# A change to a kernel

A Trainium2 kernel in raw Bass. Each change is traced through the code before it is run; then its result is given, and at the end why.

## The inputs

The reference program's inputs, by name, type and shape:

~~~text
x: float32 [4, 256, 64, 64]
L0_conv_qkv_w: float32 [768, 256, 1, 1]
L0_conv_qkv_g: float32 [768]
L0_conv_qkv_b: float32 [768]
L0_conv_qkv_m: float32 [768]
L0_conv_qkv_v: float32 [768]
L0_conv_proj_w: float32 [256, 256, 1, 1]
L0_conv_proj_g: float32 [256]
L0_conv_proj_b: float32 [256]
L0_conv_proj_m: float32 [256]
L0_conv_proj_v: float32 [256]
L0_conv_pe_w: float32 [256, 1, 7, 7]
L0_conv_pe_g: float32 [256]
L0_conv_pe_b: float32 [256]
L0_conv_pe_m: float32 [256]
L0_conv_pe_v: float32 [256]
L1_conv_w_off: float32 [27, 256, 3, 3]
L1_conv_b_off: float32 [27]
L1_conv_w_dcn: float32 [256, 256, 3, 3]
L1_conv_b_dcn: float32 [256]
~~~

## The kernel

This version passes the check below. Parts that the changes do not touch are left out, as marked.

~~~python
import numpy as np
import concourse.bass as bass
from concourse import mybir
from contextlib import ExitStack
F32 = mybir.dt.float32
F16 = mybir.dt.float16
I32 = mybir.dt.int32
ALU = mybir.AluOpType
ACT = mybir.ActivationFunctionType
AX = mybir.AxisListType
B, C, H, W = 4, 256, 64, 64
P = 128
KC = C // P
AREA = 4
NA = B * AREA
AN = H * W // AREA
HEADS, HD = 8, C // 8
HG, HQ = 2, 4
NT = AN // P
CH = AN // 512
GN_EPS, BN_EPS = 1e-5, 1e-5
SCALE = float(HD) ** -0.5
KS7 = 7
MS = 32.0
PAIRS = H // 2
TAPS = 9
GH, GW = H + 3, W + 4
REC = 2 * C
TE = 5
TCH = 8
UNITS = TAPS * 4
GROUPS = B * H * W // 512
RING = 6
QB, KB, PEB, PJB = 0, 2, 4, 6
class Chain:
    def __init__(self, eng, sem, base=0):
        self.eng, self.sem, self.base, self.n = eng, sem, base, 0
    def did(self, ins):
        ins.then_inc(self.sem, 1)
        self.n += 1
        return self.n
    def wait(self, n=None):
        self.eng.wait_ge(self.sem, self.base + (self.n if n is None else n))
    def step(self, ins):
        self.did(ins)
        self.wait()
def build(nc, xa, consts, bn, vbn, wq, wv, wp, toe, woff, boff, basep, wd, bd, out):
    top = ExitStack()
    with top:
        def sb(ctx, name, shape, dt=F32):
            return ctx.enter_context(nc.sbuf_tensor(name, shape, dt))
        def pb(ctx, name, shape, dt=F32):
            return ctx.enter_context(nc.psum_tensor(name, shape, dt))
        def sem(name):
            return top.enter_context(nc.semaphore(name))
        s_gate = sem("s_pool_gate")
        ya_d = nc.dram_tensor("attn_out", (NA, P, KC, AN), F32).ap()
        v_d = nc.dram_tensor("v_pixel_major", (NA, P, NT, C), F32).ap()
        x1_d = nc.dram_tensor("x_after_layer0", (NA, P, KC, AN), F32).ap()
        rec_d = nc.dram_tensor("reciprocals", (HQ, AN), F32).ap()
        tab = nc.dram_tensor("gather_table", (B * GH * GW, REC), F32).ap()
# ... lines 62 to 93 left out
        with ExitStack() as st:
# ... lines 95 to 104 left out
            with nc.Block() as block:
                @block.sync
                def _(sp):
                    sp.dma_start(cst[:, :, :], consts).then_inc(s_cst, 16)
                    sp.dma_start(bns[:, :, :], bn).then_inc(s_cst, 16)
                    with sp.Fori(0, NA // 2) as i:
                        for h in range(2):
                            sp.wait_ge(s_used, i * 2 + h + 1)
                            sp.dma_start(xs[:, h, :, :], xa[bass.ds(i * 2 + h, 1)].rearrange(
                                "a p k n -> p (a k) n")).then_inc(s_x[h], 16)
                @block.vector
                def _(dve):
# ... lines 117 to 121 left out
                    dve.wait_ge(s_cst, 32)
                    dve.tensor_scalar(bns[:, 3, :], bns[:, 3, :], BN_EPS, None, ALU.add).then_inc(s_bv, 1)
                    dve.wait_ge(s_bs, 1)
                    ch.step(dve.reciprocal(bsh[:, :], bsc[:, :]))
# ... lines 126 to 130 left out
                    ch.wait()
                    first = ch.n
                    STEPS = AREA * KC * CH + KC
                    with dve.Fori(0, B) as b:
                        lp = Chain(dve, s_ch, b * STEPS + first)
                        for a in range(AREA):
                            dve.wait_ge(s_x[a % 2], b * 32 + (a // 2 + 1) * 16)
# ... lines 138 to 148 left out
                        dve.wait_ge(s_agg, b + 1)
                    ch2 = Chain(dve, s_ch, first + B * STEPS)
                    groupnorm_table(dve, ch2, s_mom, s_avg, s_var, s_std, pst[:, :])
                @block.scalar
                def _(act):
                    act.wait_ge(s_bv, 1)
                    act.activation(bsc[:, :], bns[:, 3, :], ACT.Sqrt).then_inc(s_bs, 1)
                    act.wait_ge(s_var, 1)
                    act.activation(rst[:, :, :], rst[:, :, :], ACT.Sqrt, bias=epst[:, :]).then_inc(s_std, 1)
                @block.tensor
                def _(pe):
                    pe.wait_ge(s_cst, 32)
                    pe.wait_ge(s_mom, 1)
                    pe.matmul(pst[:, :], gavg, mom[:, :, :, :].rearrange("p b k s -> p (b k s)"),
                              start=True, stop=True).then_inc(s_avg, 1)
        with ExitStack() as st:
# ... lines 165 to 196 left out
            s_xin, s_cur, s_xn = sem("s_xin"), sem("s_cur"), sem("s_xn")
            s_qk, s_qke = sem("s_qk"), sem("s_qk_evac")
            s_v = sem("s_v")
            s_hl = sem("s_hilo")
            s_stk = [sem("s_stacked0"), sem("s_stacked1")]
            s_mm = sem("s_max_scores")
            s_mf = sem("s_max_taken")
            s_ve, s_tt = sem("s_v_evac"), sem("s_max_transpose_read")
            s_nm, s_mt, s_ms = sem("s_nm"), sem("s_max_transposed"), sem("s_max_split")
            s_mrow = [sem("s_maxrow0"), sem("s_maxrow1")]
            s_s, s_e, s_pv = sem("s_scores"), sem("s_exp"), sem("s_pv")
            s_fin, s_yo = sem("s_acc_copied"), sem("s_yo")
            s_out, s_vout = sem("s_att_out"), sem("s_v_out")
            s_pn, s_dv = sem("s_pool_norm"), sem("s_dve_chain2")
            s_pa, s_da = sem("s_added_by_pool"), sem("s_added_by_dve")
            s_den, s_dn, s_rc = sem("s_den"), sem("s_den_copied"), sem("s_recip")
            s_fold, s_rs, s_rl = sem("s_den_folded"), sem("s_recip_stored"), sem("s_recip_loaded")
            s_vs = sem("s_vstd")
            QKN = 2 * CH
            MXN = HQ * NT * CH
            EXN = NT * HQ * CH
            V_AT = (1, 5)
            DSLOT = 6
            RSLOT = DSLOT + 4
            YSLOT = RSLOT + 5
            QK_AT = ((DSLOT + 2, DSLOT + 6), (0, 4))
            M_END = NT * HQ - 4
            SLOTS = NT * HQ
            HP = HQ - 1
            ADDS = NT - 1
            STK = 16 * 6 * HQ
            E0 = 1024
            def mcount(j, g, n):
                return j * (HG * MXN) + (g * MXN + n)
            def qcount(j, g, n):
                return j * (HG * 2 * QKN) + (g * 2 * QKN + 2 * n)
            def share(slot, first, last, n):
                if not first <= slot < last:
                    return range(0)
                k = last - first
                return range(n * (slot - first) // k, n * (slot - first + 1) // k)
            def over_areas(eng, body):
                body(0, 0, True, False)
                with eng.Fori(1, NA - 2, 2) as i:
                    body(i, 1, False, False)
                    body(i + 1, 0, False, False)
                body(NA - 1, 1, False, True)
            with nc.Block() as block:
                @block.sync
                def _(sp):
# ... lines 247 to 249 left out
                    def load_x(j):
                        src = xa[j:j + 1] if isinstance(j, int) else xa[bass.ds(j, 1)]
                        sp.dma_start(xin[:, :, :], src.rearrange("a p k n -> p (a k) n")).then_inc(s_xin, 16)
                    def stack(j, odd, g):
                        sp.wait_ge(s_hl, j * 4 + (2 * g + 2))
                        for h in range(HQ):
                            rows = slice(HD * h, HD * h + HD)
                            for dst, r, src, t in ((qs2, 0, qkh, 0), (qs2, 1, qkl, 0), (qs2, 2, qkh, 0),
                                                   (ks2, 0, qkh, 1), (ks2, 1, qkh, 1), (ks2, 2, qkl, 1)):
                                sp.dma_start(dst[HD * r:HD * r + HD, odd, g, h, :], src[rows, t, :]
                                             ).then_inc(s_stk[g], 16)
                    def max_rows(j, odd, g):
                        sp.wait_ge(s_ms, j * (2 * HG) + (2 * g + 2))
                        for r, src in ((96, mhi), (97, mlo)):
                            sp.dma_start(qs2[r:r + 1, odd, g, :, :].rearrange("o h n -> o (h n)"),
                                         src[:, g, :]).then_inc(s_mrow[g], 16)
                    def store(dst, j, src, done):
                        to = dst[j:j + 1] if isinstance(j, int) else dst[bass.ds(j, 1)]
                        sp.dma_start(to.rearrange("a p t c -> p (a t) c"), src).then_inc(done, 16)
                    def fold_den(i, g):
                        sp.wait_ge(s_dn, i * (HG * CH) + (g + 1) * CH)
                        for h in range(HQ):
                            sp.dma_start(fold[HD * h:HD * h + HD, :], dnm[HD * h:HD * h + 1, :]).then_inc(s_fold, 16)
                    def spread_recip(i, g):
                        sp.wait_ge(s_rc, i * HG + (g + 1))
                        sp.dma_start(rec_d.rearrange("h (p n) -> (h p) n", p=HD), fold[:, :]).then_inc(s_rs, 16)
                        sp.wait_ge(s_rs, i * (HG * 16) + (g + 1) * 16)
                        for h in range(HQ):
                            sp.dma_start(dnm[HD * h:HD * h + HD, :], rec_d[h:h + 1, :].broadcast_to([HD, AN])
                                         ).then_inc(s_rl, 16)
                    yo_all = yo[:, :, :, :].rearrange("p g c n -> p g (c n)")
                    def body(i, odd, first, last):
                        if not last:
                            sp.wait_ge(s_xn, i + 1)
                            load_x(i + 1)
                        sp.wait_ge(s_ve, i * NT + NT)
                        store(v_d, i, vt[:, :, :], s_vout)
                        if not first:
                            fold_den(i - 1, 1)
                            spread_recip(i - 1, 1)
                        if not last:
                            stack(i + 1, 1 - odd, 0)
                        if not first:
                            sp.wait_ge(s_yo, i * (HG * CH))
                            store(ya_d, i - 1, yo_all, s_out)
                        max_rows(i, odd, 1)
                        fold_den(i, 0)
                        spread_recip(i, 0)
                        if not last:
                            stack(i + 1, 1 - odd, 1)
                            max_rows(i + 1, 1 - odd, 0)
                    load_x(0)
                    stack(0, 0, 0)
                    stack(0, 0, 1)
                    max_rows(0, 0, 0)
                    over_areas(sp, body)
                    fold_den(NA - 1, 1)
                    spread_recip(NA - 1, 1)
                    sp.wait_ge(s_yo, NA * HG * CH)
                    store(ya_d, NA - 1, yo_all, s_out)
                    sp.wait_ge(s_out, 16 * NA)
                    sp.wait_ge(s_vout, 16 * NA)
                @block.gpsimd
                def _(gp):
                    gp.memset(ones[:, :], 1.0).then_inc(s_ready, 1)
                    def normalise(j):
                        src = gn[:, j:j + 1, :] if isinstance(j, int) else gn[:, bass.ds(j, 1), :]
                        gp.tensor_copy(cur[:, :], src.rearrange("p a s -> p (a s)")).then_inc(s_cur, 1)
                        gp.wait_ge(s_cur, j + 1)
                        gp.wait_ge(s_xin, j * 16 + 16)
                        gp.sem_inc(s_gate, 1)
                        for k in range(KC):
                            gp.tensor_scalar(xn[:, k, :], xin[:, k, :], cur[:, 2 * k:2 * k + 1],
                                             cur[:, 2 * k + 1:2 * k + 2], ALU.mult, ALU.add).then_inc(s_pn, 1)
                        gp.wait_ge(s_pn, j * KC + KC)
                        gp.sem_inc(s_xn, 1)
                    def split(j, g):
                        gp.wait_ge(s_qke, qcount(j, g, QKN))
                        if g:
                            gp.wait_ge(s_stk[0], j * STK + STK)
                        elif not isinstance(j, int) or j:
                            gp.wait_ge(s_stk[1], j * STK)
                        gp.sem_inc(s_gate, 1)
                        for t in range(2):
                            gp.tensor_tensor(qkl[:, t, :], qkf[:, t, :], qkh[:, t, :], ALU.subtract).then_inc(s_hl, 1)
                    def add(i, g, m, h):
                        gp.wait_ge(s_e, i * (HG * EXN) + (E0 + g * EXN + (m * HQ + h + 1) * CH))
                        if m == 1:
                            gp.wait_ge(s_den, i * HG + g)
                        else:
                            gp.wait_ge(s_pa, i * (HG * ADDS * HP) + (g * ADDS * HP + (m - 2) * HP + h + 1))
                        gp.sem_inc(s_gate, 1)
                        gp.tensor_tensor(psum[:, g, h, :], pr[:, 0, h, :] if m == 1 else psum[:, g, h, :],
                                         pr[:, m % 2, h, :], ALU.add).then_inc(s_pa, 1)
                    def body(i, odd, first, last):
                        for g in range(HG):
                            if not last:
                                if g == 0:
                                    gp.wait_ge(s_v, i * NT + NT)
                                    gp.sem_inc(s_gate, 1)
                                    normalise(i + 1)
                                else:
                                    split(i + 1, 1)
                            for m in range(1, NT):
                                for h in range(HP):
                                    add(i, g, m, h)
                                if m == 3 and g == 0 and not last:
                                    split(i + 1, 0)
                    normalise(0)
                    split(0, 0)
                    split(0, 1)
                    over_areas(gp, body)
                @block.scalar
                def _(act):
                    act.sem_inc(s_e, E0)
                    act.wait_ge(s_vs, 1)
                    act.activation(vsc[:, :], vrow[:, 3, :], ACT.Sqrt).then_inc(s_vs, 1)
                    def qk_evac(j, g, n):
                        t, c = n // CH, n % CH
                        act.wait_ge(s_qk, j * (2 * QKN) + (g * QKN + n + 1))
                        if n == 0 and (g or not isinstance(j, int) or j):
                            act.wait_ge(s_hl, j * 4 + 2 * g)
                            act.wait_ge(s_stk[1 - g], j * STK + g * STK)
                        col = (QB, KB)[t] + g
                        for dst in (qkf, qkh):
                            act.activation(dst[:, t, c * 512:(c + 1) * 512], wring[(n + g) % 2][:, :],
                                           ACT.Identity, bias=bsh[:, col:col + 1], scale=bsc[:, col:col + 1]
                                           ).then_inc(s_qke, 1)
                    def copy_num(i, g):
                        act.wait_ge(s_pv, i * (HG * NT) + ((g + 1) * NT + 1))
                        act.wait_ge(s_yo, i * (HG * CH) + g * CH)
                        for c in range(CH):
                            act.copy(num[:, c, :], acc[:, c, :]).then_inc(s_fin, 1)
                    def copy_den(i, g):
                        act.wait_ge(s_den, i * HG + (g + 2))
                        act.wait_ge(s_yo, i * (HG * CH) + g * CH)
                        for c in range(CH):
                            act.copy(dnm[:, c * 512:(c + 1) * 512], wring[(c + 1 - g) % 2][:, :]).then_inc(s_dn, 1)
                    def added(i, g, m, h):
                        done = m - 2 if m > 3 else (-1, 0, 1, 1)[m]
                        if h < HP:
                            act.wait_ge(s_pa, i * (HG * ADDS * HP) + (g * ADDS * HP + (done - 1) * HP + h + 1))
                        else:
                            act.wait_ge(s_da, i * (HG * ADDS) + (g * ADDS + done))
                    def body(i, odd, first, last):
                        for g in range(HG):
                            for m in range(NT):
                                act.wait_ge(s_pv, i * (HG * NT) + (g * NT + m))
                                for h in range(HQ):
                                    slot = m * HQ + h
                                    if not (first and g == 0 and m < 2):
                                        added(i, g, m, h)
                                    for c in range(CH):
                                        n = slot * CH + c
                                        act.wait_ge(s_s, i * (HG * EXN) + (g * EXN + n + 1))
                                        act.activation(pr[:, m % 2, h, c * 512:(c + 1) * 512], ering[n % 2][:, :],
                                                       ACT.Exp).then_inc(s_e, 1)
                                    if slot in (HQ, DSLOT + 1) and not (first and g == 0):
                                        before = (i, 0) if g else (i - 1, 1)
                                        (copy_num if slot == HQ else copy_den)(*before)
                                    if not last:
                                        for n in share(slot, *QK_AT[g], QKN):
                                            qk_evac(i + 1, g, n)
                    for g in range(HG):
                        for n in range(QKN):
                            qk_evac(0, g, n)
                    over_areas(act, body)
                    copy_num(NA - 1, 1)
                    copy_den(NA - 1, 1)
                @block.vector
                def _(dve):
                    ch = Chain(dve, s_dv)
                    ch.did(dve.memset(ks2[96:98, :, :, :, :], MS))
                    dve.wait_ge(s_w, 48)
                    dve.tensor_scalar(vrow[:, 3, :], vrow[:, 3, :], BN_EPS, None, ALU.add).then_inc(s_vs, 1)
                    dve.wait_ge(s_vs, 2)
                    ch.step(dve.reciprocal(vsh[:, :], vsc[:, :]))
# ... lines 427 to 433 left out
                    def max_chunk(j, g, n):
                        dve.wait_ge(s_mm, mcount(j, g, n + 1))
                        dve.tensor_reduce(nmx[:, g, n // CH, n % CH:n % CH + 1], mring[n % 2][:, :],
                                          AX.X, ALU.max, negate=True).then_inc(s_mf, 1)
                    def max_all(j, g):
                        dve.wait_ge(s_mf, mcount(j, g, MXN))
                        dve.tensor_reduce(nm[:, g, :], nmx[:, g, :, :], AX.X, ALU.min).then_inc(s_nm, 1)
                    def max_parts(j, g):
                        dve.wait_ge(s_mt, j * HG + (g + 1))
                        dve.tensor_scalar(mrow[:, g, :], wring[1 - g][0:HQ * NT, 0:P], 1.0 / MS, None,
                                          ALU.mult).then_inc(s_tt, 1)
                        dve.wait_ge(s_tt, j * HG + (g + 1))
                        dve.wait_ge(s_mrow[g], j * 32)
                        dve.tensor_copy(mhi[:, g, :], mrow[:, g, :]).then_inc(s_ms, 1)
                        dve.wait_ge(s_ms, j * (2 * HG) + (2 * g + 1))
                        dve.tensor_tensor(mlo[:, g, :], mrow[:, g, :], mhi[:, g, :], ALU.subtract).then_inc(s_ms, 1)
                    def add(i, g, m):
                        h = HQ - 1
                        dve.wait_ge(s_e, i * (HG * EXN) + (E0 + g * EXN + (m * HQ + h + 1) * CH))
                        if m == 1:
                            dve.wait_ge(s_den, i * HG + g)
                        else:
                            dve.wait_ge(s_da, i * (HG * ADDS) + (g * ADDS + m - 1))
                        dve.tensor_tensor(psum[:, g, h, :], pr[:, 0, h, :] if m == 1 else psum[:, g, h, :],
                                          pr[:, m % 2, h, :], ALU.add).then_inc(s_da, 1)
                    def recip(i, g):
                        dve.wait_ge(s_fold, i * (HG * 16 * HQ) + (g + 1) * 16 * HQ)
                        dve.reciprocal(fold[:, :], fold[:, :]).then_inc(s_rc, 1)
                    def divide(i, g):
                        dve.wait_ge(s_fin, i * (HG * CH) + (g + 1) * CH)
                        dve.wait_ge(s_rl, i * (HG * 16 * HQ) + (g + 1) * 16 * HQ)
                        if g == 0:
                            dve.wait_ge(s_out, i * 16)
                        for c in range(CH):
                            dve.tensor_tensor(yo[:, g, c, :], num[:, c, :], dnm[:, c * 512:(c + 1) * 512], ALU.mult
                                              ).then_inc(s_yo, 1)
                    def body(i, odd, first, last):
                        for g in range(HG):
                            before = (i, 0) if g else (i - 1, 1)
                            for slot in range(SLOTS):
                                if not (g and last):
                                    for n in share(slot, 0, M_END, MXN):
                                        max_chunk(i + g, 1 - g, n)
                                    if slot == M_END - 1:
                                        max_all(i + g, 1 - g)
                                    if slot == M_END + 1:
                                        max_parts(i + g, 1 - g)
                                if g == 0:
                                    if slot == V_AT[0]:
                                        dve.wait_ge(s_vout, i * 16)
                                    for t in share(slot, *V_AT, NT):
                                        dve.wait_ge(s_v, i * NT + (t + 1))
                                        if not first:
                                            dve.wait_ge(s_pv, i * (HG * NT) + (t - NT + 2))
                                        dve.tensor_tensor(vt[:, t, :], wring[t % 2][:, 0:C], vsh[:, :], ALU.add
                                                          ).then_inc(s_ve, 1)
                                if not (first and g == 0):
                                    if slot == RSLOT:
                                        recip(*before)
                                    if slot == YSLOT:
                                        divide(*before)
                                if slot % HQ == 0 and slot // HQ >= 2:
                                    add(i, g, slot // HQ - 1)
                            add(i, g, NT - 1)
                    for n in range(MXN):
                        max_chunk(0, 0, n)
                    max_all(0, 0)
                    max_parts(0, 0)
                    over_areas(dve, body)
                    recip(NA - 1, 1)
                    divide(NA - 1, 1)
                @block.tensor
                def _(pe):
                    pe.wait_ge(s_ready, 2)
                    pe.sem_inc(s_pv, 1)
                    pe.sem_inc(s_den, 1)
                    def qk_tile(j, g, n):
                        t, c = n // CH, n % CH
                        if g == 0 and n == 0:
                            pe.wait_ge(s_xn, j + 1)
                        if n >= 2:
                            pe.wait_ge(s_qke, qcount(j, g, n - 1))
                        elif g:
                            pe.wait_ge(s_qke, qcount(j, 1, 0))
                            if n == 1 and (not isinstance(j, int) or j):
                                pe.wait_ge(s_tt, j * HG)
                        elif not isinstance(j, int) or j > 1:
                            pe.wait_ge(s_dn, j * (HG * CH) + (n - 1 - HG * CH))
                        for k in range(KC):
                            mm = pe.matmul(wring[(n + g) % 2][:, :], wqk[:, k, 2 * g + t, :],
                                           xn[:, k, c * 512:(c + 1) * 512], start=k == 0, stop=k == KC - 1)
                        mm.then_inc(s_qk, 1)
                    def v_tile(i, t, first):
                        if t >= 2:
                            pe.wait_ge(s_ve, i * NT + (t - 1))
                        elif t == 1:
                            pe.wait_ge(s_tt, i * HG + 1)
                        elif not first:
                            pe.wait_ge(s_dn, i * (HG * CH) - CH)
                        for k in range(KC):
                            mm = pe.matmul(wring[t % 2][:, 0:C], xn[:, k, t * P:(t + 1) * P], wvs[:, k, :],
                                           start=k == 0, stop=k == KC - 1)
                        mm.then_inc(s_v, 1)
                    def max_unit(j, odd, g, n):
                        h, t, c = n // (NT * CH), n // CH % NT, n % CH
                        if n == 0:
                            pe.wait_ge(s_stk[g], j * STK + STK)
                        if n >= 2 or g or not isinstance(j, int) or j:
                            pe.wait_ge(s_mf, mcount(j, g, n - 1))
                        pe.matmul(mring[n % 2][:, :], qs2[0:96, odd, g, h, t * P:(t + 1) * P],
                                  ks2[0:96, odd, g, h, c * 512:(c + 1) * 512], start=True, stop=True).then_inc(s_mm, 1)
                    def max_transpose(j, g, last):
                        pe.wait_ge(s_nm, j * HG + (g + 1))
                        if g and not last:
                            pe.wait_ge(s_qke, qcount(j + 1, 0, 3))
                        elif isinstance(j, int) and j == 0:
                            pe.wait_ge(s_qke, qcount(0, 1, QKN))
                        else:
                            pe.wait_ge(s_dn, j * (HG * CH) - (HG * CH - 1 if g == 0 else 1))
                        pe.transpose(wring[1 - g][0:HQ * NT, 0:P], nm[:, g, :], ident).then_inc(s_mt, 1)
                    def scores(i, odd, g, n):
                        m, h, c = n // (HQ * CH), n // CH % HQ, n % CH
                        if n == 0:
                            pe.wait_ge(s_mrow[g], i * 32 + 32)
                        pe.wait_ge(s_e, i * (HG * EXN) + (E0 + g * EXN + n - 1))
                        pe.matmul(ering[n % 2][:, :], ks2[:, odd, g, h, m * P:(m + 1) * P],
                                  qs2[:, odd, g, h, c * 512:(c + 1) * 512], start=True, stop=True).then_inc(s_s, 1)
                    def weigh(i, g, m, c):
                        if c == 0:
                            pe.wait_ge(s_e, i * (HG * EXN) + (E0 + g * EXN + (m + 1) * HQ * CH))
                            if m == 0 and g == 0:
                                pe.wait_ge(s_ve, i * NT + NT)
                        if m == 0 and (g or not isinstance(i, int) or i):
                            pe.wait_ge(s_fin, i * (HG * CH) + (g * CH + c + 1 - CH))
                        for h in range(HQ):
                            mm = pe.matmul(acc[HD * h:HD * h + HD, c, :], vt[:, m, P * g + HD * h:P * g + HD * h + HD],
                                           pr[:, m % 2, h, c * 512:(c + 1) * 512],
                                           start=m == 0, stop=m == NT - 1, tile_position=(0, HD * h))
                        if c == CH - 1:
                            mm.then_inc(s_pv, 1)
                    def denominators(i, g, last):
                        pe.wait_ge(s_pa, i * (HG * ADDS * HP) + (g + 1) * ADDS * HP)
                        pe.wait_ge(s_da, i * (HG * ADDS) + (g + 1) * ADDS)
                        for c in range(CH):
                            if last:
                                if g == 0 and c:
                                    pe.wait_ge(s_tt, i * HG + 2)
                                else:
                                    pe.wait_ge(s_dn, i * (HG * CH) + g * CH)
                            elif g:
                                pe.wait_ge(s_ve, i * NT + (2 * NT - 1 + c))
                            else:
                                pe.wait_ge(s_qke, qcount(i + 1, 1, 3 + c))
                            for h in range(HQ):
                                mm = pe.matmul(wring[(c + 1 - g) % 2][HD * h:HD * h + HD, :], ones[:, :],
                                               psum[:, g, h, c * 512:(c + 1) * 512],
                                               start=True, stop=True, tile_position=(0, HD * h))
                        mm.then_inc(s_den, 1)
                    def body(i, odd, first, last):
                        for g in range(HG):
                            before = (i, 0) if g else (i - 1, 1)
                            for slot in range(SLOTS):
                                m, h = slot // HQ, slot % HQ
                                units = list(() if g and last else share(slot, 0, M_END, MXN))
                                for c in range(CH):
                                    scores(i, odd, g, slot * CH + c)
                                    if c < len(units):
                                        max_unit(i + g, odd if g == 0 else 1 - odd, 1 - g, units[c])
                                if g == 0:
                                    for t in share(slot, *V_AT, NT):
                                        v_tile(i, t, first)
                                if not (first and g == 0):
                                    if slot == DSLOT:
                                        denominators(*before, g and last)
                                if not last:
                                    for n in share(slot, *QK_AT[g], QKN):
                                        qk_tile(i + 1, g, n)
                                if h % 2:
                                    if m:
                                        weigh(i, g, m - 1, h // 2)
                                    elif not (first and g == 0):
                                        weigh(*before, NT - 1, h // 2)
                                for n in units[CH:]:
                                    max_unit(i + g, odd if g == 0 else 1 - odd, 1 - g, n)
                                if slot == M_END and not (g and last):
                                    max_transpose(i + g, 1 - g, last)
                    for g in range(HG):
                        for n in range(QKN):
                            qk_tile(0, g, n)
                    for n in range(MXN):
                        max_unit(0, 0, 0, n)
# ... lines 625 to 632 left out
        with ExitStack() as st:
# ... lines 634 to 639 left out
            QUADS = 2 * TCH // 4
            with nc.Block() as block:
                @block.sync
                def _(sp):
                    for b in range(B):
                        sp.dma_start(va[:, b, :, :].rearrange("p (a t) c -> p a t c", a=AREA),
                                     v_d[b * AREA:(b + 1) * AREA].rearrange("a p t c -> p a t c")).then_inc(s_va, 16)
                    with sp.Fori(0, C // (2 * TCH)) as i:
                        for n in range(2):
                            sp.wait_ge(s_tp, i * QUADS + (n + 1) * QUADS // 2)
                            for r in range(2):
                                row = i * (2 * TCH * TE) + (r * C + n * TCH) * TE
                                src = bass.AP(toe.tensor, row * (2 * P), [[2, W], [2 * P, TCH * TE], [1, P]])
                                sp.dma_start(tb[n][W * r:W * r + W, :, :, :].rearrange("p c e w -> p (c e) w"),
                                             src).then_inc(s_t[n], 16)
                @block.tensor
                def _(pe):
                    pe.wait_ge(s_va, 16 * B)
                    pe.sem_inc(s_tp, QUADS)
                    with pe.Fori(0, C // (2 * TCH)) as i:
                        for q in range(QUADS):
# ... lines 661 to 664 left out
                            for c4 in range(4):
                                c = q * 4 + c4
                                for n, j in enumerate((0, -1, 1, -2, 2)):
                                    lo, hi = max(0, -j), PAIRS - max(0, j)
                                    mm = pe.matmul(
                                        pc[q][:, c4, :, lo:hi],
# ... lines 671 to 675 left out
                def _(gp):
                    gp.wait_ge(s_va, 16 * B)
                    with gp.Fori(0, C // (2 * TCH)) as i:
                        for n in range(2):
                            gp.wait_ge(s_tp, i * QUADS + (n + 1) * QUADS // 2)
                            gp.sem_inc(s_gate, 1)
                            gp.tensor_copy(vc[:, n, :, :, :].rearrange("p c b q -> p (b q) c"),
                                           va[:, :, :, bass.ds(i * (2 * TCH) + n * TCH, TCH)].rearrange(
                                               "p b q c -> p (b q) c")).then_inc(s_vc, 1)
                def evac(eng, copy, odd):
                    with eng.Fori(0, C // (2 * TCH)) as i:
                        for q in range(odd, QUADS, 2):
                            eng.wait_ge(s_tp, i * QUADS + QUADS + q + 1)
                            eng.wait_ge(s_te, i * QUADS + q + 4)
                            copy(va[:, :, :, bass.ds(i * (2 * TCH) + q * 4, 4)].rearrange("p b q c -> p (b q) c"),
                                 pc[q][:, :, :, :].rearrange("p c b q -> p (b q) c")).then_inc(s_te, 1)
                @block.vector
                def _(dve):
                    dve.sem_inc(s_te, 4)
                    evac(dve, dve.tensor_copy, 0)
                @block.scalar
                def _(act):
                    evac(act, act.copy, 1)
        with ExitStack() as st:
# ... lines 700 to 716 left out
            NTL = KC * CH
            with nc.Block() as block:
                @block.sync
                def _(sp):
                    sp.dma_start(wpj[:, :, :, :], wp).then_inc(s_w, 16)
                    with sp.Fori(0, NA) as i:
                        sp.wait_ge(s_x1, i * NTL + 1)
                        sp.dma_start(ya[:, :, :], ya_d[bass.ds(i, 1)].rearrange("a p k n -> p (a k) n")
                                     ).then_inc(s_in, 16)
                        sp.dma_start(xr[:, :, :], xa[bass.ds(i, 1)].rearrange("a p k n -> p (a k) n")
                                     ).then_inc(s_in, 16)
                        sp.wait_ge(s_x1, i * NTL + NTL + 1)
                        sp.dma_start(x1_d[bass.ds(i, 1)].rearrange("a p k n -> p (a k) n"), x1[:, :, :]
                                     ).then_inc(s_x1o, 16)
                    sp.wait_ge(s_x1o, 16 * NA)
                @block.gpsimd
                def _(gp):
                    gp.sem_inc(s_x1, 1)
                    vtile = va[:, :, :, :].rearrange("p b q c -> p (b q) c")
                    with gp.Fori(0, NA) as i:
                        gp.wait_ge(s_tr, i * NTL)
                        gp.sem_inc(s_gate, 1)
                        gp.tensor_copy(pin[:, :, :], vtile[:, bass.ds(i * NT, NT), :]).then_inc(s_pin, 1)
# ... lines 740 to 783 left out
                def _(dve):
                    with dve.Fori(0, NA) as i:
                        dve.wait_ge(s_in, i * 32 + 32)
                        dve.wait_ge(s_pj, i * NTL)
                        for n in range(NTL):
                            k, c = n // CH, n % CH
                            sl = slice(c * 512, (c + 1) * 512)
                            dve.wait_ge(s_pes, i * NTL + n + 1)
                            dve.tensor_tensor(y[:, k, sl], pes[:, k, sl], ya[:, k, sl], ALU.add).then_inc(s_y, 1)
                        dve.wait_ge(s_x1o, i * 16)
                        for n in range(NTL):
                            k, c = n // CH, n % CH
                            sl = slice(c * 512, (c + 1) * 512)
                            dve.wait_ge(s_pje, i * NTL + n + 1)
                            dve.tensor_tensor(x1[:, k, sl], pj[:, k, sl], xr[:, k, sl], ALU.add).then_inc(s_x1, 1)
                        for n in range(NTL):
                            k, c = n // CH, n % CH
# ... lines 801 to 818 left out
        with ExitStack() as st:
            NTB = H * W // P
# ... lines 821 to 851 left out
            with nc.Block() as block:
# ... lines 853 to 882 left out
                def _(gp):
# ... lines 884 to 888 left out
                    with gp.Fori(0, B) as b:
# ... lines 890 to 893 left out
                        for a in range(AREA):
# ... lines 895 to 897 left out
                            for k in range(KC):
                                gp.tensor_scalar(xq[:, k, :], xin[:, k, :], cur[:, 2 * k:2 * k + 1],
                                                 cur[:, 2 * k + 1:2 * k + 2], ALU.mult, ALU.add).then_inc(s_xq, 1)
                        gp.wait_ge(s_xq, (b + 1) * (AREA * KC))
                        gp.sem_inc(s_gate, 1)
# ... lines 903 to 950 left out
                def _(dve):
                    dve.wait_ge(s_c, 48)
                    dve.wait_ge(s_z, 4)
                    STEPS = 21
                    with dve.Fori(0, B) as b:
# ... lines 956 to 960 left out
                        for a in range(AREA):
                            dve.wait_ge(s_xin, (b * AREA + a + 1) * 16)
                            for k in range(KC):
                                dve.tensor_scalar(xp[:, k, 1 + 16 * a:17 + 16 * a, 1:1 + W],
                                                  xin[:, k, :].rearrange("p (y x) -> p y x", x=W),
                                                  curv[:, 2 * k:2 * k + 1], curv[:, 2 * k + 1:2 * k + 2],
                                                  ALU.mult, ALU.add).then_inc(s_xp, 1)
                        dve.wait_ge(s_xp, (b + 1) * (AREA * KC))
                        for g in range(2):
# ... lines 970 to 1010 left out
            with nc.Block() as block:
                @block.vector
                def _(dve):
                    for b in range(1, B):
                        part = idx[:, b * 8:(b + 1) * 8, :].rearrange("p g u -> p (g u)")
                        dve.tensor_scalar(part, part, float(b * GH * GW), None, ALU.add).then_inc(s_ib, 1)
                    dve.wait_ge(s_ib, B - 1)
        with ExitStack() as st:
# ... lines 1019 to 1023 left out
            NP = 4
# ... lines 1025 to 1039 left out
            IT = GROUPS // 2
            with nc.Block() as block:
# ... lines 1042 to 1073 left out
                        def evac(e, q):
                            n = e * PAIRS6 + q
                            tap, half = q // 2, q % 2
                            act.wait_ge(s_tr, i * (2 * PAIRS6) + n + 3)
                            if half == 0:
                                act.wait_ge(s_mm, (i * 2 + e) * TAPS + tap + 1)
                            act.copy(smt[:, tap % 3, :, 256 * half:256 * half + 256].rearrange(
                                "p k (t n) -> p t k n", t=2), ptr[n % 3][:, :, :, :]).then_inc(s_te, 1)
# ... lines 1082 to 1093 left out
                def _(dve):
# ... lines 1095 to 1097 left out
                    def fetch(e, g):
                        dve.tensor_copy(idc[:, e, :], idx[:, bass.ds(g, 1), :].rearrange("p g u -> p (g u)")
                                        ).then_inc(s_ids, 1)
                        dve.tensor_copy(wtc[:, e, :, :], wts[:, bass.ds(g, 1), :, :].rearrange(
                            "p g u n -> p (g u) n")).then_inc(s_ids, 1)
# ... lines 1103 to 1105 left out
                    with dve.Fori(0, IT) as i:
                        for e in range(2):
# ... lines 1108 to 1110 left out
                            for q in range(PAIRS6):
                                n0 = e * UNITS + 2 * q
                                c0 = i * (4 * UNITS) + 2 * n0
                                for s in range(2):
# ... lines 1115 to 1118 left out
                                    dve.scalar_tensor_tensor(pb1[:, n % NP, :], gat[:, u % RING, 1, :],
                                                             wtc[:, e, u, 1:2], pa[:, n % NP, :],
                                                             ALU.mult, ALU.add).then_inc(s_c, 1)
                                for s in range(2):
                                    n, u = n0 + s, 2 * q + s
                                    dve.wait_ge(s_c, c0 + s + 1)
                                    dve.scalar_tensor_tensor(pb2[:, n % NP, :], gat[:, u % RING, 2, :],
                                                             wtc[:, e, u, 2:3], pb1[:, n % NP, :],
                                                             ALU.mult, ALU.add).then_inc(s_c, 1)
                                dve.wait_ge(s_tr, i * (2 * PAIRS6) + n0 // 2 + 1)
                                for s in range(2):
                                    n, u = n0 + s, 2 * q + s
                                    dve.wait_ge(s_c, c0 + s + 3)
                                    dve.scalar_tensor_tensor(sm[:, n % NP, :], gat[:, u % RING, 3, :],
                                                             wtc[:, e, u, 3:4], pb2[:, n % NP, :],
                                                             ALU.mult, ALU.add).then_inc(s_sm, 1)
                            dve.wait_ge(s_sm, i * (2 * UNITS) + (e + 1) * UNITS + RING)
                            dve.wait_ge(s_xr, i * 32 + e * 16 + 16)
                            dve.wait_ge(s_o[e], i * 16)
                            dve.wait_ge(s_mm, (i * 2 + e + 1) * TAPS + 3)
                            for o in range(KC):
                                dve.scalar_tensor_tensor(ob[:, e, o, :], pac[e][o][:, :], bds[:, o:o + 1],
                                                         xr[:, o, :], ALU.add, ALU.add).then_inc(s_fin, 1)
                @block.tensor
                def _(pe):
# ... lines 1144 to 1147 left out
                        def product(e, tap):
                            pe.wait_ge(s_te, i * (2 * PAIRS6) + e * PAIRS6 + 2 * tap + 2 + 3)
                            if tap == 0:
                                pe.wait_ge(s_fin, (i * 2 + e + 1) * KC)
                            for o in range(KC):
                                for k in range(KC):
                                    mm = pe.matmul(pac[e][o][:, :], wds[:, k, tap, o * P:(o + 1) * P],
                                                   smt[:, tap % 3, k, :], start=tap == 0 and k == 0,
                                                   stop=tap == TAPS - 1 and k == KC - 1)
                            mm.then_inc(s_mm, 1)
# ... lines 1158 to 1170 left out
def kernel(x, **w):
# ... lines 1172 to 1179 left out
    def cols(v):
        return v.reshape(KC, P).T
    def rows(v):
        return np.moveaxis(v.reshape(KC, P, *v.shape[1:]), 0, 1)
# ... lines 1184 to 1221 left out
    args = {n: nc.dram_tensor(n, a.shape, mybir.dt.from_np(a.dtype), kind="ExternalInput").ap()
            for n, a in arrays.items()}
    args["out"] = nc.dram_tensor("out", (NA, P, KC, AN), F32, kind="ExternalOutput").ap()
# ... lines 1225 to 1229 left out
~~~

## The check

Each version is built for the chip and then run in the instruction-level simulator with its race detector on. The run must end, and the outputs must be finite and agree with the reference within bounds. A version can fail by a data race, a semaphore race, a deadlock, NaN or inf, wrong values, a read of memory that it has not written, or a refusal by the build. The simulator fills memory that was never written with NaN and refuses most reads of bytes that still belong to an earlier tile. The race detector takes semaphore waits and drains, with what follows from them, as order. Queue order serves between TensorE's matmuls and transposes, except in the row-tile case below; on another engine it does not order a compute instruction's write after an earlier compute instruction's read, whatever the distance. It also counts as data races, when nothing orders them, two engines on one PSUM bank and 32-partition quadrant, reads included; two matmuls from different row tiles of one tiling mode into one bank and quadrant; and two Pool instructions in which different Q7 cores both read or both write the same 16 partitions, the cores being counted from each operand's start partition. A wait on an engine's compute instruction covers its earlier compute instructions. Most reads of SBUF or PSUM bytes last written under another tensor's name are refused, padding included.

## Change 1, to the kernel above

~~~diff
--- before.py
+++ after.py
@@ -215,11 +215,11 @@
             QKN = 2 * CH
             MXN = HQ * NT * CH
             EXN = NT * HQ * CH
-            V_AT = (1, 5)
-            DSLOT = 6
+            V_AT = (1, NT + 1)
+            DSLOT = NT + 1
             RSLOT = DSLOT + 4
             YSLOT = RSLOT + 5
-            QK_AT = ((DSLOT + 2, DSLOT + 6), (0, 4))
+            QK_AT = (DSLOT + 4, DSLOT + 12)
             M_END = NT * HQ - 4
             SLOTS = NT * HQ
             HP = HQ - 1
@@ -287,11 +287,10 @@
                         if not first:
                             fold_den(i - 1, 1)
                             spread_recip(i - 1, 1)
+                            sp.wait_ge(s_yo, i * (HG * CH))
+                            store(ya_d, i - 1, yo_all, s_out)
                         if not last:
                             stack(i + 1, 1 - odd, 0)
-                        if not first:
-                            sp.wait_ge(s_yo, i * (HG * CH))
-                            store(ya_d, i - 1, yo_all, s_out)
                         max_rows(i, odd, 1)
                         fold_den(i, 0)
                         spread_recip(i, 0)
@@ -343,18 +342,15 @@
                                          pr[:, m % 2, h, :], ALU.add).then_inc(s_pa, 1)
                     def body(i, odd, first, last):
                         for g in range(HG):
-                            if not last:
-                                if g == 0:
+                            for m in range(1, NT):
+                                for h in range(HP):
+                                    add(i, g, m, h)
+                                if m == 1 and g == 0 and not last:
                                     gp.wait_ge(s_v, i * NT + NT)
                                     gp.sem_inc(s_gate, 1)
                                     normalise(i + 1)
-                                else:
-                                    split(i + 1, 1)
-                            for m in range(1, NT):
-                                for h in range(HP):
-                                    add(i, g, m, h)
-                                if m == 3 and g == 0 and not last:
-                                    split(i + 1, 0)
+                                if m == 5 and not last:
+                                    split(i + 1, g)
                     normalise(0)
                     split(0, 0)
                     split(0, 1)
@@ -408,7 +404,7 @@
                                         before = (i, 0) if g else (i - 1, 1)
                                         (copy_num if slot == HQ else copy_den)(*before)
                                     if not last:
-                                        for n in share(slot, *QK_AT[g], QKN):
+                                        for n in share(slot, *QK_AT, QKN):
                                             qk_evac(i + 1, g, n)
                     for g in range(HG):
                         for n in range(QKN):
@@ -511,25 +507,26 @@
                         t, c = n // CH, n % CH
                         if g == 0 and n == 0:
                             pe.wait_ge(s_xn, j + 1)
-                        if n >= 2:
-                            pe.wait_ge(s_qke, qcount(j, g, n - 1))
+                        if n >= 2 or (isinstance(j, int) and j == 0):
+                            if g or n >= 2:
+                                pe.wait_ge(s_qke, qcount(j, g, n - 1))
                         elif g:
-                            pe.wait_ge(s_qke, qcount(j, 1, 0))
-                            if n == 1 and (not isinstance(j, int) or j):
-                                pe.wait_ge(s_tt, j * HG)
-                        elif not isinstance(j, int) or j > 1:
-                            pe.wait_ge(s_dn, j * (HG * CH) + (n - 1 - HG * CH))
+                            pe.wait_ge(s_dn, j * (HG * CH) + (n + 1 - CH - CH))
+                        elif isinstance(j, int) and j == 1:
+                            pe.wait_ge(s_ve, NT)
+                        else:
+                            pe.wait_ge(s_dn, j * (HG * CH) + (n + 1 - CH - HG * CH))
                         for k in range(KC):
                             mm = pe.matmul(wring[(n + g) % 2][:, :], wqk[:, k, 2 * g + t, :],
                                            xn[:, k, c * 512:(c + 1) * 512], start=k == 0, stop=k == KC - 1)
                         mm.then_inc(s_qk, 1)
-                    def v_tile(i, t, first):
+                    def v_tile(i, t):
                         if t >= 2:
                             pe.wait_ge(s_ve, i * NT + (t - 1))
                         elif t == 1:
                             pe.wait_ge(s_tt, i * HG + 1)
-                        elif not first:
-                            pe.wait_ge(s_dn, i * (HG * CH) - CH)
+                        else:
+                            pe.wait_ge(s_qke, qcount(i, 1, QKN))
                         for k in range(KC):
                             mm = pe.matmul(wring[t % 2][:, 0:C], xn[:, k, t * P:(t + 1) * P], wvs[:, k, :],
                                            start=k == 0, stop=k == KC - 1)
@@ -544,12 +541,12 @@
                                   ks2[0:96, odd, g, h, c * 512:(c + 1) * 512], start=True, stop=True).then_inc(s_mm, 1)
                     def max_transpose(j, g, last):
                         pe.wait_ge(s_nm, j * HG + (g + 1))
-                        if g and not last:
+                        if g and last:
+                            pe.wait_ge(s_dn, j * (HG * CH) - 1)
+                        elif g:
                             pe.wait_ge(s_qke, qcount(j + 1, 0, 3))
-                        elif isinstance(j, int) and j == 0:
-                            pe.wait_ge(s_qke, qcount(0, 1, QKN))
                         else:
-                            pe.wait_ge(s_dn, j * (HG * CH) - (HG * CH - 1 if g == 0 else 1))
+                            pe.wait_ge(s_qke, qcount(j, 1, 3))
                         pe.transpose(wring[1 - g][0:HQ * NT, 0:P], nm[:, g, :], ident).then_inc(s_mt, 1)
                     def scores(i, odd, g, n):
                         m, h, c = n // (HQ * CH), n // CH % HQ, n % CH
@@ -561,8 +558,8 @@
                     def weigh(i, g, m, c):
                         if c == 0:
                             pe.wait_ge(s_e, i * (HG * EXN) + (E0 + g * EXN + (m + 1) * HQ * CH))
-                            if m == 0 and g == 0:
-                                pe.wait_ge(s_ve, i * NT + NT)
+                            if g == 0:
+                                pe.wait_ge(s_ve, i * NT + (m + 1))
                         if m == 0 and (g or not isinstance(i, int) or i):
                             pe.wait_ge(s_fin, i * (HG * CH) + (g * CH + c + 1 - CH))
                         for h in range(HQ):
@@ -575,15 +572,14 @@
                         pe.wait_ge(s_pa, i * (HG * ADDS * HP) + (g + 1) * ADDS * HP)
                         pe.wait_ge(s_da, i * (HG * ADDS) + (g + 1) * ADDS)
                         for c in range(CH):
-                            if last:
-                                if g == 0 and c:
-                                    pe.wait_ge(s_tt, i * HG + 2)
-                                else:
-                                    pe.wait_ge(s_dn, i * (HG * CH) + g * CH)
+                            if g == 0 and c:
+                                pe.wait_ge(s_tt, i * HG + 2)
+                            elif last:
+                                pe.wait_ge(s_dn, i * (HG * CH) + g * CH)
                             elif g:
                                 pe.wait_ge(s_ve, i * NT + (2 * NT - 1 + c))
                             else:
-                                pe.wait_ge(s_qke, qcount(i + 1, 1, 3 + c))
+                                pe.wait_ge(s_qke, qcount(i + 1, 0, QKN))
                             for h in range(HQ):
                                 mm = pe.matmul(wring[(c + 1 - g) % 2][HD * h:HD * h + HD, :], ones[:, :],
                                                psum[:, g, h, c * 512:(c + 1) * 512],
@@ -601,12 +597,12 @@
                                         max_unit(i + g, odd if g == 0 else 1 - odd, 1 - g, units[c])
                                 if g == 0:
                                     for t in share(slot, *V_AT, NT):
-                                        v_tile(i, t, first)
+                                        v_tile(i, t)
                                 if not (first and g == 0):
                                     if slot == DSLOT:
                                         denominators(*before, g and last)
                                 if not last:
-                                    for n in share(slot, *QK_AT[g], QKN):
+                                    for n in share(slot, *QK_AT, QKN):
                                         qk_tile(i + 1, g, n)
                                 if h % 2:
                                     if m:
~~~

### Trace

1. Hunks in the diff's order.
 - Constants: with NT = 8, V_AT = (1, 9), DSLOT = 9, RSLOT = 13, YSLOT = 18 and QK_AT = (13, 21) for both g.
 - Sync: the `ya_d` store moves ahead of `stack(i + 1, 1 - odd, 0)`.
 - Pool: `normalise(i + 1)` moves after the m = 1 adds, `split(i + 1, g)` after the m = 5 adds.
 - ScalarE: one `QK_AT` serves both groups.
 - `qk_tile`: new waits for j = 0, for g = 1, for j = 1 and for the general case (`wring`, s_qke, s_dn, s_ve).
 - `v_tile`: t = 0 waits on s_qke.
 - `max_transpose`: waits on s_qke, or s_dn in the last area.
 - `weigh`: s_ve is waited on per m.
 - `denominators`: s_tt, s_dn, s_ve and s_qke waits are rearranged.
 - Call sites: `v_tile(i, t)` and `share(slot, *QK_AT, QKN)`.

2. Order of the two `wring` buffers in a steady area i. With 4 tiles over 8 slots, `share` gives n = 0, 1, 2, 3 at slots 14, 16, 18, 20.
 - g = 0: v tiles t = 0..7 at slots 1..8 use wring[t % 2]. `denominators(i-1, 1)` at slot 9 uses 0 then 1. `qk_tile(i+1, 0, n)` uses 0, 1, 0, 1. `max_transpose(i, 1)` at slot 28 uses 0.
 - g = 1: `denominators(i, 0)` uses 1 then 0. `qk_tile(i+1, 1, n)` uses 1, 0, 1, 0. `max_transpose(i+1, 0)` uses 1.

3. Pool and sync order: could the moves form a cycle? `add(i, 0, 1, h)` waits s_den >= 2i, met by `denominators(i-1, 0)` in the previous area. Pool then waits s_v >= 8i + 8. PE reaches v tile 7 at slot 8, and ScalarE exps at m = 2 and 3 need only `done` = 1, which Pool has already counted for h < HP. Exps at m = 4 need the m = 2 adds, after `normalise`, but v tile 7 does not need those exps. `split(i+1, 0)` after m = 5 needs the evacuations through slot 20; exps for m = 7 need `done` = 5, issued before the split. On sync, the moved store waits s_yo >= 4i, from `divide(i-1, 1)` at slot 18, which needs `spread_recip(i-1, 1)`, issued just before it, and the s_fin count of `copy_num(i-1, 1)` on ScalarE. `max_unit(i+1, ..., 0)` needs `stack(i+1, ..., 0)` only from the start of g = 1. No cycle appears.

4. `vt`, read by `weigh` and written by VectorE. Evacuation t waits s_pv >= 16i + t - 6, the count after `weigh(i-1, 1, t)` with the initial 1 included; for t = 7 that is 16i + 1, reached at slot 3. The new read wait is `pe.wait_ge(s_ve, i * NT + (m + 1))`. `weigh(i, 0, 0)` at slot 5 needs 8i + 1, from slot 1. Both directions are covered.

5. `v_tile` 0 writes wring[0]; its last user is `qk_tile(i, 1, 3)`, whose two evacuations are the end of `qcount(i, 1, QKN)`. t = 1 writes wring[1], last read by `max_parts(i, 0)`, which is s_tt 2i + 1. The counts match.

6. `denominators(i-1, 1)`: s_ve >= 8i + 7 then 8i + 8, tiles 6 and 7, the right buffers. `denominators(i, 0)`: c = 0 uses wring[1], last used by `qk_tile(i+1, 0, 3)`, covered by `qcount(i + 1, 0, QKN)`. c = 1 uses wring[0], after `max_transpose(i, 1)`, covered by s_tt 2i + 2. In the last area c = 0 waits s_dn 4i, the copy of wring[1] for (i-1, 1). These hold.

7. `max_transpose(j, 0)` uses wring[1] after `qk_tile(j, 1, 2)`, and `qcount(j, 1, 3)` covers it, 14 for j = 0. `max_transpose(j, 1)` uses wring[0] after `qk_tile(j+1, 0, 2)`, count 3; in the last area s_dn 4j - 1 covers the wring[0] copy. These hold too.

8. `qk_tile` with j = i + 1 in the steady loop. g = 0: s_dn >= 4i + n - 1, so 4i - 1 and 4i for n = 0 and 1, the copies of wring[0] and wring[1]. g = 1: s_dn >= 4i + n + 1, the copies of wring[1] and wring[0] from `copy_den(i, 0)`. j = 1 waits s_ve 8, all v tiles. All are right.

9. `qk_tile` with j = 0, in the PE preamble `for g in range(HG): for n in range(QKN): qk_tile(0, g, n)`. The new lines are `if n >= 2 or (isinstance(j, int) and j == 0): if g or n >= 2: pe.wait_ge(s_qke, qcount(j, g, n - 1))`. Group 0 writes wring 0, 1, 0, 1. n = 2 waits qcount 2, tile 0 evacuated, and n = 3 waits 4, tile 1 evacuated.
 Group 1 starts with n = 0 on wring[(0 + 1) % 2] = wring[1], whose last user is tile (0, 0, 3). Its wait is qcount(0, 1, -1) = 0 + (8 - 2) = 6. ScalarE raises s_qke twice per tile (qkf, then qkh), so 6 means tiles 0, 1 and 2 are evacuated. Tile 3's two activations raise it to 7 and 8. The removed branch waited `qcount(j, 1, 0)` = 8 here.

10. Does anything else order `qk_tile(0, 1, 0)` after evacuation (0, 0, 3)? `pe.wait_ge(s_xn, j + 1)` runs only for g = 0, n = 0. The only other PE semaphore waits before it are s_ready and the smaller s_qke values. Queue order on PE says nothing about ScalarE reads. So once s_qke is 6, PE may write wring[1] with `start` while ScalarE reads `wring[(3 + 0) % 2]` = wring[1] for tile 3, twice. The two accesses share bytes, and the Trainium skill's PSUM page says a TensorE write and a ScalarE read in one bank and quadrant at once collide without arbitration. n = 1 then waits 8 and n = 2 waits 10, but the n = 0 matmuls have already been issued.

11. The off-by-one comes from the parity shift: `(n + g) % 2` makes group 1's tile 0 follow group 0's tile 3 immediately in the same buffer, whereas `n - 1` leaves the immediately preceding tile unread. The left-out definition of `wring` cannot repair this, since both accesses index the same element.

12. Weighing: the steady-state waits close, and no cycle or illegal operand was found. The preamble access is unordered on every schedule and comes at the start of the attention phase, before any later result could differ. Wrong q/k values could follow, but the unordered PE write against ScalarE's reads is met first. The forecast is a data race on wring[1].

Verdict before the run: it fails with a data race (chance of passing: 4 in 100).

### Result

The version failed with a data race.

~~~text
PsumBankConflict: PSUM bank conflict (core 0): Activation READ(wring1) and the earlier PE WRITE(wring1) both use PSUM bank 5, partitions 0-31, and nothing orders them: the earlier instruction is PE instruction #10 and engine Activation is only synchronized with PE instructions through #9.
Prior Instruction I-6414 :  PE Matmult wait:S[s_qk_evac]>=6 out=[dt.float32@wring1_set:[[512, 128], [1, 512]]] in=[dt.float32@xn_set:[[2048, 128], [1, 512]], dt.float32@wqk_set+256:[[1024, 128], [1, 128]]] start_tensor_calc=True stop_tensor_calc=False tile_size=(128, 128) tile_position=(0, 0) 
Current Instruction I-1816 : ACT Activation wait:S[s_qk]>=4 out=[dt.float32@qkf_set+1536:[[2048, 128], [1, 512]]] in=[dt.float32@wring1_set:[[512, 128], [1, 512]], dt.float32@bsh_set+2:[[8, 128], [1, 1]], dt.float32@bsc_set+2:[[8, 128], [1, 1]], 0] func=ActivationFunctionType.Identity  update:S[s_qk_evac]++1
~~~

## Trying a fix

Steps 9 and 10 found this fault. The PE line's `s_qk_evac>=6` is `qcount(0, 1, -1)`; the Activation line's `s_qk>=4` and `qkf_set+1536` identify tile 3's first evacuation from `wring1`. Clamping n - 1 at 0 supplies the missing wait for 8.

~~~diff
--- before.py
+++ after.py
@@ -510,5 +510,5 @@
                         if n >= 2 or (isinstance(j, int) and j == 0):
                             if g or n >= 2:
-                                pe.wait_ge(s_qke, qcount(j, g, n - 1))
+                                pe.wait_ge(s_qke, qcount(j, g, max(n - 1, 0)))
                         elif g:
                             pe.wait_ge(s_dn, j * (HG * CH) + (n + 1 - CH - CH))
~~~

Group 1 of area 0 now waits for 8, 8, 10 and 12, so each reused buffer has both its evacuations behind it. ScalarE raises the count to 8 without needing group 1's tiles, so no deadlock arises; other calls keep their counts. The v, denominator, transpose and later q/k waits recount correctly. The remaining risk is a hidden second fault in the shifted schedule or the left-out tail. Chance of passing: 88 in 100.

The patched version passed the check.

The patched version passed the check, and was not run on a chip. That confirms the wait of 8 as the missing order in the preamble. The patch cures the fault and gives up no part of the change: tile (0, 1, 0) waits for the evacuations its buffer needs, and the 8 for n = 1 was already there. The risk that the forecast saw in the shifted schedule and the left-out tail did not show under this check; the other hunks passed together, not one by one.

## Why change 1 failed

The deciding rule is in the check as described: two engines on one PSUM bank and 32-partition quadrant, reads included, need an order. The Trainium skill's PSUM page gives the reason: a TensorE write and a ScalarE read there at once collide without arbitration, and the data may be wrong. By that page the missing wait could harm a chip too. Before the change, `pe.wait_ge(s_qke, qcount(j, 1, 0))` protected this tile.

The trace in hindsight. Steps 9 and 10 decided it, and both hold: the wait reached 6 where 8 was needed. The pass of the patched version, which changes this wait alone, agrees under the check with steps 3 to 8: no cycle from the moved Pool and sync work, and sufficient steady-state `wring` and `vt` waits. The finding did not rest on left-out lines; step 11 notes that the definition of `wring` is not printed, and the message confirms the shared buffer.

To carry over. When separate wait branches are merged into one count formula for a two-buffer ring, evaluate it at the first tile of each group: here n - 1 turned negative and dropped the last tile of the previous group, which held the same buffer.
